# A change to a kernel

A Trainium2 kernel in raw Bass. Each change is traced through the code before it is run; then its result is given, and at the end why.

## The inputs

From the reference program:

~~~python
kernel_name = 'mk_seq_preln_d1_jaxref_r4_61c83c'
_drawn_inputs = setup_inputs
def setup_inputs(seed: int=0):
    np.random.seed(seed)
    _w = jnp.asarray
    def _L0_attn_setup():
        import jax, jax.numpy as jnp
        import numpy as np
        D_MODEL = 256
        N_HEADS = 16
        D_HEAD = D_MODEL // N_HEADS
        B, T = (2, 512)
        EPS = 1e-05
        key = jax.random.key(seed)
        ks = jax.random.split(key, 5)
        s = 1.0 / np.sqrt(D_MODEL)
        return {'x': jax.random.normal(ks[0], (B, T, D_MODEL), dtype=jnp.float32), 'W_q': jax.random.normal(ks[1], (D_MODEL, D_MODEL), dtype=jnp.float32) * s, 'W_k': jax.random.normal(ks[2], (D_MODEL, D_MODEL), dtype=jnp.float32) * s, 'W_v': jax.random.normal(ks[3], (D_MODEL, D_MODEL), dtype=jnp.float32) * s, 'W_o': jax.random.normal(ks[4], (D_MODEL, D_MODEL), dtype=jnp.float32) * s, 'gn_weight': jnp.ones((D_MODEL,), dtype=jnp.float32), 'gn_bias': jnp.zeros((D_MODEL,), dtype=jnp.float32)}
    _L0_attn_in = _L0_attn_setup()
    def _L0_ffn_setup():
        import jax, jax.numpy as jnp
        import numpy as np
        E = 8
        TOPK = 2
        PRIME = 11
        HASH_OFF = 7919
        N_SHARED = 1
        key = jax.random.key(seed)
        ks = jax.random.split(key, 8)
        B, T, C, Hs, Hr = (4, 2048, 256, 512, 256)
        sc = lambda k, shape, fan: jax.random.normal(k, shape, jnp.float32) * fan ** (-0.5)
        return {'x': jax.random.normal(ks[0], (B, T, C), jnp.float32), 't_emb': jax.random.normal(ks[1], (B, C), jnp.float32), 'sw1': sc(ks[2], (C, Hs), C), 'sb1': jnp.zeros((Hs,), jnp.float32), 'sw3': sc(ks[3], (C, Hs), C), 'sb3': jnp.zeros((Hs,), jnp.float32), 'sw2': sc(ks[4], (Hs, C), Hs), 'sb2': jnp.zeros((C,), jnp.float32), 'w1': sc(ks[5], (E, C, Hr), C), 'b1': jnp.zeros((E, Hr), jnp.float32), 'w2': sc(ks[6], (E, Hr, C), Hr), 'b2': jnp.zeros((E, C), jnp.float32)}
    _L0_ffn_in = _L0_ffn_setup()
    _d = {'L0_attn_x': _L0_attn_in['x'], 'L0_attn_W_q': _L0_attn_in['W_q'], 'L0_attn_W_k': _L0_attn_in['W_k'], 'L0_attn_W_v': _L0_attn_in['W_v'], 'L0_attn_W_o': _L0_attn_in['W_o'], 'L0_attn_gn_weight': _L0_attn_in['gn_weight'], 'L0_attn_gn_bias': _L0_attn_in['gn_bias'], 'L0_ffn_t_emb': _L0_ffn_in['t_emb'], 'L0_ffn_sw1': _L0_ffn_in['sw1'], 'L0_ffn_sb1': _L0_ffn_in['sb1'], 'L0_ffn_sw3': _L0_ffn_in['sw3'], 'L0_ffn_sb3': _L0_ffn_in['sb3'], 'L0_ffn_sw2': _L0_ffn_in['sw2'], 'L0_ffn_sb2': _L0_ffn_in['sb2'], 'L0_ffn_w1': _L0_ffn_in['w1'], 'L0_ffn_b1': _L0_ffn_in['b1'], 'L0_ffn_w2': _L0_ffn_in['w2'], 'L0_ffn_b2': _L0_ffn_in['b2']}
    _x0 = _d['L0_attn_x']
    _d['L0_attn_x'] = jax.random.normal(jax.random.fold_in(jax.random.key(seed), 1), (4, 1024, 256), dtype=_x0.dtype)
    del _x0
    return _d
def setup_inputs(seed=0):
    import zlib
    import numpy as np
    out = dict(_drawn_inputs(seed))
    spreads = {'L0_attn_gn_weight': (1.0, 0.2),
     'L0_attn_gn_bias': (0.0, 0.1),
     'L0_ffn_sb1': (0.0, 0.375),
     'L0_ffn_sb3': (0.0, 0.393),
     'L0_ffn_sb2': (0.0, 0.1),
     'L0_ffn_b1': (0.0, 0.503),
     'L0_ffn_b2': (0.0, 0.341)}
    factors = {}
    for name, (base, spread) in spreads.items():
        noise = np.random.default_rng([zlib.crc32(name.encode()), seed]).standard_normal(out[name].shape)
        drawn = base * np.exp(spread * noise) if base else spread * noise
        out[name] = jnp.asarray(drawn.astype(out[name].dtype))
    for name, factor in factors.items():
        out[name] = (out[name] * factor).astype(out[name].dtype)
    return out
~~~

## The kernel

This version passes the check below. Parts that the changes do not touch are left out, as marked.

~~~python
import itertools
from contextlib import ExitStack
import concourse.bass as bass
from concourse import mybir
F32 = mybir.dt.float32
F32R = mybir.dt.float32r
ALU = mybir.AluOpType
ACT = mybir.ActivationFunctionType
P = 128
NBATCH, T, D = 4, 1024, 256
CB = D // P
NH, DH = 16, 16
EPS = 1e-5
SUPER = 256
NSUP = T // SUPER
PARTS = NBATCH * NSUP
TILES = SUPER // P
CH = 64
CPS = SUPER // CH
CPB = T // CH
GROUPS = NH * DH // P
PAIRS = 4
NE = 8
HS, HR = 512, 256
MS, MR = HS // P, HR // P
HALF = T // 2
WARM_UP = (5, 2)
# ... lines 28 to 33 stand in the diff
MASK_W = 3 * P + CH + 4
class SplitWeight:
    def __init__(self, nc, ctx, name, shape, lo_first=False):
        if not lo_first:
            self.hi = ctx.enter_context(nc.sbuf_tensor(name + "_hi", shape, F32R))
        with nc.sbuf_tensor(name + "_raw", shape, F32) as self.raw:
            pass
        self.lo = ctx.enter_context(nc.sbuf_tensor(name + "_lo", shape, F32R))
        if lo_first:
            self.hi = ctx.enter_context(nc.sbuf_tensor(name + "_hi", shape, F32R))
    def flat(self, part, first=0, end=None):
        a = part[:, first:end]
        return a.rearrange("p a b -> p (a b)") if len(a.shape) == 3 else a.rearrange("p a b c -> p (a b c)")
class JoinedWeight:
    def __init__(self, nc, ctx, name, shape):
        p, n, *rest = shape
        with ExitStack() as at:
            at.enter_context(nc.sbuf_tensor(name + "_before", shape, F32))
            self.raw = at.enter_context(nc.sbuf_tensor(name + "_raw", shape, F32))
        self.both = ctx.enter_context(nc.sbuf_tensor(name + "_both", [p, 2 * n, *rest], F32R))
        self.hi, self.lo = self.both[:, 0:n], self.both[:, n:2 * n]
def moe_retention(nc, xa, xs, wattn, gnw, gnb, sw1, sw3, sw2, w1, w2, sb1, sb3, b1, sb2, b2, decay, masks, out):
    bias_dram = nc.dram_tensor("bias_scratch", [NE, D], F32).ap()
    x1_dram = nc.dram_tensor("x1_scratch", [NBATCH, P, NE * D], F32).ap()
    last = NBATCH - 1
    with ExitStack() as ctx:
        def sem(name):
            return ctx.enter_context(nc.semaphore(name))
        banks = [ctx.enter_context(nc.psum_tensor(f"bank{i}", [P, 512], F32)) for i in range(8)]
        p_bank, y_bank = banks[0:4], banks[4]
        a_bank, b_bank, c_bank = banks[5:8]
        last_out_bank = (c_bank, p_bank[2], y_bank, p_bank[3])
        h1_bank, h3_bank = (a_bank, p_bank[0]), (b_bank, p_bank[1])
        t2_bank = (b_bank, a_bank, p_bank[0], p_bank[1])
        e_bank, o_bank = (p_bank[2], p_bank[3], a_bank, b_bank), (y_bank, c_bank)
        def sb(name, shape, dt=F32, stack=ctx):
            return stack.enter_context(nc.sbuf_tensor(name, shape, dt))
        sw1_split = SplitWeight(nc, ctx, "sw1", [P, CB, HS])
        sw3_split = SplitWeight(nc, ctx, "sw3", [P, CB, HS])
        sw2_split = JoinedWeight(nc, ctx, "sw2", [P, MS, D])
# ... lines 74 to 89 left out
        s1b = sb("s1b", [P, MS])
        s3b = sb("s3b", [P, MS])
        r1b = sb("r1b", [P, NE, MR])
        slot_bias = sb("slot_bias", [P, NE, D])
# ... lines 94 to 97 left out
        with ExitStack() as phase1:
# ... lines 99 to 106 left out
            state = [sb_1(f"state{i}", [P, GROUPS, CPS + 1, 32]) for i in range(2)]
            qT = [sb_1(f"qT{i}", [P, GROUPS, SUPER]) for i in range(2)]
            keo = sb_1("keo", [P, CPS, GROUPS, 2, CH])
            kexp = sb_1("kexp", [P, CPS, GROUPS * PAIRS, 32])
            vexp = [sb_1(f"vexp{i}", [P, CPS, GROUPS * PAIRS, 32]) for i in range(2)]
            pm = [sb_1(f"pm{p}", [P, CPS * GROUPS, CH]) for p in range(PAIRS)]
            yhi, ylo = [None] * 2, [None] * 2
            for i in range(2):
                yhi[i] = sb_1(f"yhi{i}", [P, GROUPS, NE, P], F32R)
                if i:
                    with nc.sbuf_tensor("slot_scratch", [P, 3, D], F32) as slot_scratch:
# ... lines 118 to 130 left out
        ghi0 = sb("ghi0", [P, MS, HALF], F32R)
        glo0 = sb("glo0", [P, MS, HALF], F32R)
        xr = sb("xr", [P, NE, D])
        ghi = [ghi0, sb("ghi1", [P, MS, HALF], F32R)]
        glo = [glo0, sb("glo1", [P, MS, HALF], F32R)]
# ... lines 136 to 138 left out
        def const(name):
            return msk[:, slice(*MASK_COLS[name])]
        def slots_of_y():
            return y_bank[:].rearrange("p (g n s) -> p g s n", g=GROUPS, s=NE)
# ... lines 143 to 158 left out
        sc_done, pm_ready, y_done, yhi_ready, ylo_ready, y_stats = (
            sem(n) for n in ("sc_done", "pm_ready", "y_done", "yhi_ready", "ylo_ready", "y_stats"))
# ... lines 161 to 167 left out
        c2_landed, bias_landed, xr_landed, stored = (sem(n) for n in ("c2_landed", "bias_landed", "xr_landed", "stored"))
        xl_landed = [sem(f"xl{i}_landed") for i in range(2)]
        bias_part, bias_stored, slots_landed = sem("bias_part"), sem("bias_stored"), sem("slots_landed")
# ... lines 171 to 176 left out
        o_half = sem("o_half")
        e_done, gelu_ready, ehi_ready, elo_ready, slot_done, biased, o_ready = (
            sem(n) for n in ("e_done", "gelu_ready", "ehi_ready", "elo_ready", "slot_done", "biased", "o_ready"))
        block = ctx.enter_context(nc.Block())
        def ffn_piece(i):
            if i < 2:
                return (sw1_split, sw3_split)[i], slice(0, CB)
            if i == 6:
                return sw2_split, slice(0, MS)
            w, n = (w1_split, i - 2) if i < 6 else (w2_split, i - 7)
            return w, slice(2 * n, 2 * n + 2)
        @block.sync
        def _(sp):
            def load_x(h):
                if h >= NSUP:
                    sp.wait_ge(t_done, h - NSUP + 1)
                sp.dma_start(xin[h % NSUP][:], xa[h]).then_inc(x_landed[h % NSUP], 16)
            def load_ffn(i, half):
                w, at = ffn_piece(i)
                n = (at.stop - at.start) // 2
                at = slice(at.start + n * half, at.start + n * (half + 1))
                src = (sw1, sw3, w1, w1, w1, w1, sw2, w2, w2, w2, w2)[i]
                sp.dma_start(w.raw[:, at], src[:, at]).then_inc(ffn_landed[i], 16)
            def slots_of(x, j):
                return x.rearrange("p (s d) -> p s d", s=NE)[:, 2 * j:2 * j + 2, :]
            def store_x1(b, j):
                sp.wait_ge(x1_ready, b * 4 + (j + 1))
                sp.dma_start(slots_of(x1_dram[b], j), xres[:, 2 * j:2 * j + 2, :]).then_inc(x1_stored[j], 16)
            def next_xres(b, j):
                if b:
                    sp.wait_ge(x1_stored[j], b * 16)
                sp.dma_start(xres[:, 2 * j:2 * j + 2, :], slots_of(xs[b], j)).then_inc(xres_landed[j], 16)
# ... lines 209 to 219 stand in the diff
            load_x(0)
            sp.dma_start(msk[:], masks).then_inc(msk_landed, 16)
            load_x(1)
            sp.dma_start(dec[:], decay).then_inc(dec_landed, 16)
            load_x(2)
            load_x(3)
            sp.dma_start(gn_w[:], gnw).then_inc(gn_landed, 16)
            sp.dma_start(gn_b[:], gnb).then_inc(gn_landed, 16)
            load_x(4)
            load_ffn(0, 0)
            load_ffn(0, 1)
            load_x(5)
            load_ffn(1, 0)
            load_ffn(1, 1)
            sp.dma_start(bias_in[:, 0, :], b2).then_inc(bias_landed, 16)
            sp.dma_start(bias_in[1:NE, 1, :], b2[0:NE - 1]).then_inc(bias_landed, 16)
            sp.dma_start(bias_in[0:1, 1, :], b2[NE - 1:NE]).then_inc(bias_landed, 16)
            sp.dma_start(bias_in[:, 2, :], sb2.partition_broadcast(NE)).then_inc(bias_landed, 16)
            sp.dma_start(wo_raw[:], wattn[:, 3]).then_inc(w_landed[3], 16)
            for dst, src in ((s1b, sb1), (s3b, sb3), (r1b, b1)):
                sp.dma_start(dst[:], src).then_inc(c2_landed, 16)
            def step(h):
                b, s = h // NSUP, h % NSUP
                sp.wait_ge(sc_done, h + 1)
# ... lines 244 to 247 left out
                if h in LOAD_STEPS:
                    load_ffn(2 + LOAD_STEPS.index(h), 0)
                sp.wait_ge(s_done, h + 1)
# ... lines 251 to 254 left out
                if h in LOAD_STEPS:
                    load_ffn(2 + LOAD_STEPS.index(h), 1)
                sp.wait_ge(y_done, h + 1)
# ... lines 258 to 262 left out
                if h == 3:
                    sp.wait_ge(bias_part, 4)
                    sp.dma_start(bias_dram, bias_in[:, 0, :]).then_inc(bias_stored, 16)
                if h == 10:
                    sp.wait_ge(bias_stored, 16)
                if h in (10, 14):
                    load_slot_bias((h - 10) // 2)
                    load_slot_bias((h - 10) // 2 + 1)
                if h + 3 <= PARTS:
                    sp.wait_ge(t_done, h + 3)
                if h + 6 < PARTS:
                    load_x(h + 6)
                if h == 11:
                    load_xl(0, 0)
                if h == 13:
                    load_xl(0, 1)
            for h in range(PARTS):
                step(h)
            sp.dma_start(xr[:], x1_dram[0]).then_inc(xr_landed, 16)
            for j in (2, 3):
                store_x1(last - 1, j)
            for j in range(4):
                next_xres(last, j)
            sp.wait_ge(t2_done, 4)
            for half in range(2):
                load_xl(1, half)
            for j in range(4):
                store_x1(last, j)
# ... lines 291 to 304 stand in the diff
            def split_product(o, w, x, first=True, last=True):
                n = len(w)
                for c in range(n):
                    for j, (l, r) in enumerate(((0, 0), (1, 0), (0, 1))):
                        mm = nc.tensor.matmul(o, w[c][l], x[c][r], start=first and c == 0 and j == 0,
                                              stop=last and c == n - 1 and j == 2)
                return mm
            def wide_product(o, x, w):
                n = len(w)
                for c in range(n):
                    hi, lo = x[c]
                    nc.tensor.matmul(o.rearrange("p (k d) -> p k d", k=2), hi, w[c], start=c == 0, stop=c == n - 1, skip_group_check=True)
                    mm = nc.tensor.matmul(o[:, 0:D], lo, w[c][:, 0, :], start=False, stop=c == n - 1, skip_group_check=True)
                return mm
            def transpose_x(h):
                pe.wait_ge(xn_ready, h + 1)
                if h:
                    pe.wait_ge(qT_ready, h)
                for c in range(CB):
                    for t in range(TILES):
                        mm = nc.tensor.transpose(b_bank[:, c * SUPER + t * P:c * SUPER + (t + 1) * P],
                                                 xin[h % NSUP][:, t, c * P:(c + 1) * P], ident)
                mm.then_inc(t_done, 1)
            def project_v(h):
# ... lines 329 to 332 left out
                for t in range(TILES):
                    w = [(xhi[:, c, t * P:(t + 1) * P], xlo[:, c, t * P:(t + 1) * P]) for c in range(CB)]
                    mm = split_product(a_bank[:, t * D:(t + 1) * D], w, [(wqkv_split.hi[:, 2, c, :], wqkv_split.lo[:, 2, c, :]) for c in range(CB)])
                mm.then_inc(v_done, 1)
            def project_channels(bank, i, done):
                x = [(xhi[:, c, :], xlo[:, c, :]) for c in range(CB)]
                for g in range(GROUPS):
                    w = [(wqkv_split.hi[:, i, c, g * P:(g + 1) * P], wqkv_split.lo[:, i, c, g * P:(g + 1) * P]) for c in range(CB)]
                    mm = split_product(bank[:, g * SUPER:(g + 1) * SUPER], w, x)
                mm.then_inc(done, 1)
# ... lines 343 to 353 left out
            def k_by_tokens(h):
                pe.wait_ge(kT_ready, h + 1)
                for t in range(TILES):
                    for g in range(GROUPS):
                        o = (t * GROUPS + g) * P
                        mm = nc.tensor.transpose(c_bank[:, o:o + P], kT[:, g, t * P:(t + 1) * P], ident)
                mm.then_inc(kt_done, 1)
            def scores(h):
# ... lines 362 to 369 left out
                    pe.wait_ge(x1_ready, (b - 1) * 4 + 2)
                elif b > 1:
                    pe.wait_ge(x1_ready, (b - 1) * 4)
                for c in range(CPS):
                    for g in range(GROUPS):
                        o = (c * GROUPS + g) * CH
                        for p in range(PAIRS):
                            at = slice(32 * p, 32 * p + 32)
                            mm = nc.tensor.matmul(p_bank[p][:, o:o + CH], keo[at, c, g, :, :],
                                                  qT[h % 2][at, g, c * CH:(c + 1) * CH], start=True, stop=True)
                mm.then_inc(sc_done, 1)
            def state_sums(h):
                pe.wait_ge(kexp_copied, h + 1)
                pe.wait_ge(v_copied, h + 1)
                for c in range(CPS):
                    n = 2 - c % 2
                    for g in range(GROUPS):
                        o = (g * CPS + c) * 32
                        for p in range(PAIRS):
                            r = g * PAIRS + p
                            mm = nc.tensor.matmul(a_bank[32 * p:32 * p + 32, o:o + n * 32].rearrange("p (n e) -> p n e", n=n),
# ... lines 391 to 399 stand in the diff
                    for g in range(GROUPS):
# ... lines 401 to 417 stand in the diff
            def head_vars(b, bank):
                pe.wait_ge(gn_e, b + 1)
                nc.tensor.matmul(bank[:, 8:8 + GROUPS], headmean, y_e[:], start=True, stop=True).then_inc(gn_var, 1)
            def output_bias(b, bank):
                pe.wait_ge(bb_ready, b + 1)
                for c in range(CB):
                    mm = nc.tensor.matmul(bank[:, 0:D], y_bb[:, c, :], wo_raw[:, c, :], start=(c == 0), stop=(c == CB - 1))
                mm.then_inc(ob_done, 1)
            def output(b, j, bank):
                if j == 0:
                    pe.wait_ge(ylo_ready, (b + 1) * NSUP)
                    pe.wait_ge(wolo_ready, b + 1)
                for i in range(2):
                    w = [(yhi[b % 2][:, c, 2 * j + i, :], ylo[b % 2][:, c, 2 * j + i, :]) for c in range(CB)]
                    mm = split_product(bank[:, i * D:(i + 1) * D], w, [(wo_hi[:, c, :], wo_lo[:, c, :]) for c in range(CB)])
                mm.then_inc(o_done, 1)
            def step(h):
                b, s = h // NSUP, h % NSUP
                if h == 0:
                    project_k(1)
                state_sums(h)
                if 0 < h < PARTS - 1:
                    project_k(h + 1)
                if b and s == 0:
                    pe.wait_ge(pm_ready, h * PAIRS + 1)
                    head_means(b - 1, p_bank[0])
                if h + 1 < PARTS:
                    project_q(h + 1)
                else:
# ... lines 447 to 461 stand in the diff
                    pe.wait_ge(pm_ready, h * PAIRS + 2)
                    output_bias(b - 1, p_bank[1])
                if b and s >= 2 and h + 1 < PARTS:
                    for j in range(2 * (s - 2), 2 * (s - 2) + 2):
                        pe.wait_ge(pm_ready, h * PAIRS + (j + 1))
                        output(b - 1, j, p_bank[j])
                if h + 1 < PARTS:
                    k_by_tokens(h + 1)
                    project_v(h + 1)
                    if h + 2 < PARTS:
                        transpose_x(h + 2)
                    scores(h + 1)
            def transpose_x2(j):
                half, c = j // CB, j % CB
                if c == 0:
                    pe.wait_ge(xn2_ready, half + 1)
                for t in range(4):
                    mm = nc.tensor.transpose(t2_bank[j][:, t * P:(t + 1) * P],
                                             xl[:, 4 * half + t, c * P:(c + 1) * P], ident)
                mm.then_inc(t2_done, 1)
            def shared(b, i):
                half, m = i // MS, i % MS
                if i == 0:
                    pe.wait_ge(x2lo_ready, b * 4 + 2)
                elif i == MS:
# ... lines 487 to 493 left out
            def expert(b, q):
# ... lines 495 to 501 left out
                for m in range(MR):
                    w = [(w1_split.hi[:, e, c, m * P:(m + 1) * P], w1_split.lo[:, e, c, m * P:(m + 1) * P]) for c in range(CB)]
                    mm = split_product(e_bank[q % 4][:, m * 2 * P:(m + 1) * 2 * P], w, x)
                mm.then_inc(e_done, 1)
            def slot(b, s):
                if s in (0, 4):
                    pe.wait_ge(glo_ready, b * 8 + (s + 4))
                if s >= 2:
                    pe.wait_ge(o_ready, b * NE + (s - 1))
                half, at = s // 4, slice(s % 4 * P, (s % 4 + 1) * P)
                g = [(ghi[half][:, m, at], glo[half][:, m, at]) for m in range(MS)]
                w = [sw2_split.both[:, m::MS, :] for m in range(MS)]
# ... lines 514 to 522 left out
            def experts(b):
                for q in range(3):
                    expert(b, q)
                for q in range(3, NE):
                    expert(b, q)
                    slot(b, q - 3)
                for i in range(NE - 3, NE):
                    slot(b, i)
# ... lines 531 to 545 left out
            for h in range(PARTS):
# ... lines 547 to 550 left out
            head_means(last, c_bank)
            shared(0, 1)
            head_vars(last, c_bank)
            shared(0, 2)
            shared(0, 3)
            pe.wait_ge(x1_ready, last * 4)
            output_bias(last, p_bank[3])
            for j in range(4):
                if j == 3:
                    pe.wait_ge(ob_copied, NBATCH)
                output(last, j, last_out_bank[j])
            for i in range(MS, 2 * MS):
# ... lines 563 to 565 left out
            with pe.Fori(0, last) as b:
                experts(b)
                for i in range(2 * MS):
                    shared(b + 1, i)
            experts(last)
        @block.scalar
        def _(act):
# ... lines 573 to 595 left out
            def high_y(h):
                b, s = h // NSUP, h % NSUP
                act.wait_ge(y_done, h + 1)
# ... lines 599 to 614 left out
            def high_ffn(i):
                w, at = ffn_piece(i)
                act.wait_ge(ffn_landed[i], 32)
                if i >= 6:
                    nc.scalar.activation(w.raw[:, at], w.raw[:, at], ACT.Copy, scale=0.5 if i == 6 else 0.25).then_inc(ffn_scaled, 1)
                    act.wait_ge(ffn_scaled, i - 5)
                nc.scalar.activation(w.hi[:, at], w.raw[:, at], ACT.Copy).then_inc(ffn_hi, 1)
            def step(h):
# ... lines 623 to 625 left out
                if h + 1 < PARTS:
# ... lines 627 to 633 left out
                if h + 1 < PARTS:
                    copy_k(h + 1)
                    copy_v(h + 1)
                if h + 2 < PARTS:
                    high_x(h + 2)
                if h in HIGH_STEPS:
                    high_ffn(HIGH_STEPS.index(h))
# ... lines 641 to 652 left out
            def silu(b, i):
                m = i % MS
# ... lines 655 to 658 left out
            def high_gate(b, i):
                act.wait_ge(gf_ready, b * 8 + (i + 1))
                nc.scalar.activation(ghi[i // MS][:, i % MS, :], gf[i % 3][:], ACT.Copy).then_inc(ghi_ready, 1)
            def experts(b, more):
                for q in range(NE):
                    e = ORDER[q]
                    act.wait_ge(e_done, b * NE + (q + 1))
                    if q >= 2:
                        act.wait_ge(elo_ready, b * NE + (q - 1))
                    for m in range(MR):
                        ge = nc.scalar.activation(hf[q % 2][:, m, :], e_bank[q % 4][:, m * 2 * P:(m + 1) * 2 * P], ACT.Gelu,
                                                  bias=r1b[:, e, m:m + 1])
                    ge.then_inc(gelu_ready, 1)
                    act.wait_ge(gelu_ready, b * NE + (q + 1))
                    if q >= 4:
                        act.wait_ge(slot_done, b * NE + (q - 2))
                    nc.scalar.activation(ehi[expert_buffer(e)][:], hf[q % 2][:], ACT.Copy).then_inc(ehi_ready, 1)
                    if q == 1:
                        high_gate(b, 2 * MS - 1)
                if more:
                    for j in range(4):
                        high_x2(b + 1, j)
# ... lines 681 to 694 left out
            for h in range(PARTS):
# ... lines 696 to 700 left out
            high_wo(last)
            silu(0, 2)
            silu(0, 3)
            copy_bias(last, p_bank[3])
# ... lines 705 to 710 left out
            with act.Fori(0, last) as b:
                experts(b, True)
                for i in range(2 * MS):
# ... lines 714 to 716 left out
            experts(last, False)
        @block.vector
        def _(dve):
# ... lines 720 to 722 left out
            def ln_sums(h):
# ... lines 724 to 733 left out
                nc.vector.tensor_scalar(ln_ve[:], ln_mv[:, :, 1], EPS, None, ALU.add).then_inc(ln_var, 1)
# ... lines 735 to 748 left out
            def decay_q(h):
                dve.wait_ge(q_done, h + 1)
                nc.vector.tensor_tensor(qT[h % 2][:], b_bank[:].rearrange("p (g t) -> p g t", g=GROUPS), dec[:, 0],
                                        ALU.mult).then_inc(qT_ready, 1)
            def mask_scores(h, pairs):
                dve.wait_ge(sc_done, h + 1)
                for p in pairs:
                    nc.vector.tensor_tensor(pm[p][:], p_bank[p][:].rearrange("p (a i) -> p a i", i=CH),
                                            causal.unsqueeze(1).broadcast_to([P, CPS * GROUPS, CH]), ALU.mult).then_inc(pm_ready, 1)
            def add_state(h):
                b, s = h // NSUP, h % NSUP
                now = state[h % 2]
# ... lines 761 to 764 left out
                else:
                    dve.wait_ge(s_carried, b * (NSUP - 1) + s)
                    nc.vector.tensor_tensor(now[:, :, 1:3, :], sums[:, :, 0:2, :],
                                            now[:, :, 0, :].unsqueeze(2).broadcast_to([P, GROUPS, 2, 32]), ALU.add).then_inc(s_first, 1)
                dve.wait_ge(s_first, h + 1)
                nc.vector.tensor_tensor(now[:, :, 3:5, :], sums[:, :, 2:4, :],
                                        now[:, :, 2, :].unsqueeze(2).broadcast_to([P, GROUPS, 2, 32]), ALU.add).then_inc(s_ready, 1)
            def carry_state(h):
                if h % NSUP == NSUP - 1:
                    return
                now, then = state[h % 2], state[(h + 1) % 2]
# ... lines 776 to 779 left out
            def low_y(h):
                b, s = h // NSUP, h % NSUP
                at = slice(s * (SUPER // NE), (s + 1) * (SUPER // NE))
# ... lines 783 to 785 left out
                nc.vector.tensor_tensor(ylo[b % 2][:, :, :, at], slots_of_y(), yhi[b % 2][:, :, :, at].bitcast(F32),
                                        ALU.subtract).then_inc(ylo_ready, 1)
            def y_sums(h):
                dve.wait_ge(yhi_ready, h + 1)
                for g in range(GROUPS):
                    st = nc.vector.bn_stats(y_st[:, g, h % NSUP, :], y_bank[:, g * SUPER:(g + 1) * SUPER])
                st.then_inc(y_stats, 1)
            def gn_channels(b):
                passed(y_stats, (b + 1) * NSUP)
# ... lines 795 to 797 left out
            def gn_spread(b, bank):
# ... lines 799 to 804 left out
                nc.vector.tensor_tensor(y_e[:], y_dd[:], y_mv[:, :, 1], ALU.add).then_inc(gn_e, 1)
            def gn_eps(b, bank):
                dve.wait_ge(gn_var, b + 1)
                nc.vector.tensor_scalar(y_ve[:], bank[:, 8:8 + GROUPS], EPS, None, ALU.add).then_inc(gn_ve, 1)
# ... lines 809 to 815 left out
            def low_wo(b):
# ... lines 817 to 819 left out
                for c in range(CB):
                    lo = nc.vector.scalar_tensor_tensor(wo_lo[:, c, :], wo_raw[:, c, :], y_a[:, c:c + 1], wo_hi[:, c, :].bitcast(F32),
                                                        ALU.mult, ALU.subtract)
                lo.then_inc(wolo_ready, 1)
            def residual(b, j, bank):
# ... lines 825 to 827 left out
                nc.vector.tensor_tensor(part, bank[:], part, ALU.add).then_inc(x1_ready, 1)
            def step(h):
                b, s = h // NSUP, h % NSUP
                if h + 1 < PARTS:
# ... lines 832 to 838 left out
                else:
# ... lines 840 to 842 left out
                    low_x2(0, 0)
                    low_x2(0, 1)
                    low_x2(0, 2)
                    low_x2(0, 3)
                if b and s == 1:
                    low_wo(b - 1)
                if h + 3 < PARTS:
                    ln_sums(h + 3)
                elif h + 3 == PARTS:
                    ln2_sums(0, 0)
                elif h + 2 == PARTS:
                    ln2_sums(0, 1)
                if b and s == 0:
                    gn_eps(b - 1, p_bank[0])
                if h + 1 == PARTS:
# ... lines 858 to 865 left out
                if h + 3 < PARTS:
                    ln_apply(h + 3)
                else:
                    ln2_apply(0, h + 3 - PARTS)
# ... lines 870 to 872 left out
                if h + 2 < PARTS:
# ... lines 874 to 878 left out
            def ln2_sums(b, half):
                dve.wait_ge(xl_landed[half], (b + 1) * 16)
                for t in range(4):
                    bs = nc.vector.bn_stats(ln2_st[:, t, :], xl[:, 4 * half + t, :])
                bs.then_inc(ln2_stats, 1)
                passed(ln2_stats, b * 2 + (half + 1))
                for t in range(4):
                    ag = nc.vector.bn_aggr(ln2_mv[:, t, :], ln2_st[:, t, :])
                ag.then_inc(ln2_aggr, 1)
                dve.wait_ge(ln2_aggr, b * 2 + (half + 1))
                nc.vector.tensor_scalar(ln2_ve[:], ln2_mv[:, :, 1], EPS, None, ALU.add).then_inc(ln2_var, 1)
            def ln2_apply(b, half):
                dve.wait_ge(ln2_rstd, b * 2 + (half + 1))
                for t in range(4):
                    ts = nc.vector.tensor_scalar(xl[:, 4 * half + t, :], xl[:, 4 * half + t, :], ln2_mv[:, t, 0:1], ln2_r[:, t:t + 1],
                                                 ALU.subtract, ALU.mult)
                ts.then_inc(xn2_ready, 1)
            def turn_x2(b, first, end):
                for n in range(first, end):
# ... lines 898 to 905 left out
            def low_x2(b, j):
                half, c = j // CB, j % CB
                dve.wait_ge(x2hi_ready, b * 4 + (j + 1))
                at = slice(half * HALF, (half + 1) * HALF)
                src = t2_bank[j][:] if isinstance(b, int) and b == 0 else x2t[:, c, at]
                tt = nc.vector.tensor_tensor(x2lo[:, c, at], src, x2hi[:, c, at].bitcast(F32), ALU.subtract)
                if half == 0:
                    tt = nc.vector.tensor_tensor(x2lo[:, c, T:T + P], src[:, 0:P], x2hi[:, c, T:T + P].bitcast(F32), ALU.subtract)
                tt.then_inc(x2lo_ready, 1)
            def gate(b, i):
                m = i % MS
                if i >= 3:
                    dve.wait_ge(glo_ready, b * 8 + (i - 2))
                dve.wait_ge(h3_done, b * 8 + (i + 1))
                dve.wait_ge(sil_ready, b * 8 + (i + 1))
                nc.vector.scalar_tensor_tensor(gf[i % 3][:], h3_bank[i % 2][:], s3b[:, m:m + 1], sil[i % 2][:],
                                               ALU.add, ALU.mult).then_inc(gf_ready, 1)
            def low_gate(b, i):
                half, m = i // MS, i % MS
                dve.wait_ge(ghi_ready, b * 8 + (i + 1))
                nc.vector.tensor_tensor(glo[half][:, m, :], gf[i % 3][:], ghi[half][:, m, :].bitcast(F32),
                                        ALU.subtract).then_inc(glo_ready, 1)
            def low_expert(b, q):
                k = expert_buffer(ORDER[q])
                dve.wait_ge(ehi_ready, b * NE + (q + 1))
# ... lines 931 to 965 stand in the diff
            ln_apply(0)
            def low_w(i):
                lo, raw, hi = (w[:, (1, 0, 2)[i]] for w in (wqkv_split.lo, wqkv_split.raw, wqkv_split.hi))
                dve.wait_ge(whi_ready, i + 1)
                nc.vector.tensor_tensor(lo, raw, hi.bitcast(F32), ALU.subtract).then_inc(wlo_ready, 1)
            low_w(0)
            low_w(1)
            low_x(0)
            low_w(2)
            ln_sums(1)
            ln_apply(1)
            dve.wait_ge(msk_landed, 16)
            dve.wait_ge(dec_landed, 16)
            decay_k(0)
            decay_q(0)
            ln_sums(2)
            low_x(1)
            ln_apply(2)
            dve.wait_ge(gn_landed, 32)
            for h in range(PARTS):
                step(h)
            gate(0, 0)
            gn_spread(last, c_bank)
            low_gate(0, 0)
            gate(0, 1)
            gn_eps(last, c_bank)
            low_gate(0, 1)
            gn_affine(last)
            low_wo(last)
# ... lines 995 to 1013 stand in the diff
            def passed(s, value):
                pool.wait_ge(s, value)
                pool.sem_inc(pool_passed, 1)
            def ln_power(h):
                pool.wait_ge(ln_var, h + 1)
                nc.gpsimd.tensor_tensor(ln_r[:], ln_ve[:], minus_half[:, 0:TILES], ALU.pow).then_inc(ln_rstd, 1)
            def gn_power(b):
                pool.wait_ge(gn_ve, b + 1)
                nc.gpsimd.tensor_tensor(y_r[:], y_ve[:], minus_half[:, 0:GROUPS], ALU.pow).then_inc(gn_rstd, 1)
            def spread_bias(b):
                pool.wait_ge(gn_ready, b + 1)
                if b:
                    pool.wait_ge(ob_done, b)
                nc.gpsimd.tensor_copy(y_bb[:], y_b[:].unsqueeze(2).broadcast_to([P, GROUPS, P])).then_inc(bb_ready, 1)
            def bias_xres(b):
                pool.wait_ge(ob_copied, b + 1)
                for j in range(4):
                    pool.wait_ge(xres_landed[j], (b + 1) * 16)
                    part = xres[:, 2 * j:2 * j + 2, :]
                    nc.gpsimd.tensor_tensor(part, part, o_bias[:].unsqueeze(1).broadcast_to([P, 2, D]), ALU.add).then_inc(xres_biased, 1)
            def low_ffn(i):
                w, at = ffn_piece(i)
                passed(ffn_hi, i + 1)
                nc.gpsimd.tensor_tensor(w.lo[:, at], w.raw[:, at], w.hi[:, at].bitcast(F32), ALU.subtract).then_inc(ffn_lo, 1)
            def step(h):
                b, s = h // NSUP, h % NSUP
                if b and s == 0:
                    gn_power(b - 1)
                if b and s == 1:
                    spread_bias(b - 1)
                if h + 3 < PARTS:
                    ln_power(h + 3)
                if h + 3 >= PARTS and h + 1 < PARTS:
                    ln2_power(0, h + 3 - PARTS)
                if b and s == 0:
                    pool.wait_ge(gn_ready, b)
                elif h + 3 < PARTS:
                    pool.wait_ge(xn_ready, h + 4)
                elif h + 1 < PARTS:
                    pool.wait_ge(xn2_ready, h + 4 - PARTS)
                if h == 1:
                    slot_biases()
                if b and s == 1:
                    bias_xres(b - 1)
                if h in LOW_STEPS:
                    low_ffn(LOW_STEPS.index(h))
# ... lines 1060 to 1071 stand in the diff
                nc.gpsimd.tensor_tensor(at, at, bias_in[:, 1, :], ALU.add).then_inc(bias_part, 1)
                pool.wait_ge(bias_part, 1)
                nc.gpsimd.tensor_scalar(at, at, 0.5, None, ALU.mult).then_inc(bias_part, 1)
                pool.wait_ge(bias_part, 2)
                nc.gpsimd.tensor_tensor(at, at, bias_in[:, 2, :], ALU.add).then_inc(bias_part, 1)
                pool.wait_ge(bias_part, 3)
                nc.gpsimd.tensor_scalar(at, at, 0.5, None, ALU.mult).then_inc(bias_part, 1)
            nc.gpsimd.memset(minus_half[:], -0.5).then_inc(half_set, 1)
            pool.wait_ge(half_set, 1)
            nc.gpsimd.memset(kexp[:], 0.0).then_inc(kexp_cleared, 1)
            for h in range(3):
                ln_power(h)
            for h in range(PARTS):
                step(h)
# ... lines 1086 to 1095 stand in the diff
    time = (np.arange(CH // NE)[:, None] * NE + residue[None, :]).reshape(-1)
    t = (np.arange(CPS)[:, None] * CH + time[None, :]).reshape(-1).astype(np.float64)
    gamma = 1.0 - 2.0 ** (-5.0 - np.arange(NH, dtype=np.float64))
    head = (np.arange(GROUPS)[None, :] * P + np.arange(P)[:, None]) // DH
    decay = np.stack([gamma[head][:, :, None] ** t * DH ** -0.5, gamma[head][:, :, None] ** -t], 1).astype(np.float32)
    masks = np.zeros((P, MASK_W), np.float32)
    own = (np.arange(P)[:, None] // DH == np.arange(P)[None, :] // DH).astype(np.float32)
    masks[:, slice(*MASK_COLS["ident"])] = np.eye(P)
    masks[:, slice(*MASK_COLS["blockmask"])] = own
    masks[:, slice(*MASK_COLS["headmean"])] = own / DH
    masks[:, slice(*MASK_COLS["causal"])] = np.tile(time[None, :] >= time[:, None], (2, 1))
    masks[:, slice(*MASK_COLS["fade"])] = gamma[head] ** SUPER
    masks[:, slice(*MASK_COLS["parity"])] = (np.arange(P)[:, None] // DH % 2) == np.arange(2)[None, :]
    return decay, masks, residue
def kernel(**inputs):
    import numpy as np
    import concourse.bacc as bacc
    from concourse.bass_utils import run_bass_kernel_spmd
    f = {k: np.asarray(v) for k, v in inputs.items()}
    decay, masks, residue = constants()
    def by_partition(w):
        return w.reshape(-1, P, w.shape[-1]).transpose(1, 0, 2)
    x = f["L0_attn_x"].reshape(NBATCH, CPB, CH // NE, NE, D)[:, :, :, residue, :]
    x_chunks = x.reshape(NBATCH * NSUP, TILES, P, D).transpose(0, 2, 1, 3)
    x_slots = x.transpose(0, 3, 1, 2, 4).reshape(NBATCH, NE, P, D).transpose(0, 2, 1, 3).reshape(NBATCH, P, NE * D)
    arrays = {
# ... lines 1122 to 1131 left out
        "sb1": f["L0_ffn_sb1"].reshape(MS, P).T,
        "sb3": f["L0_ffn_sb3"].reshape(MS, P).T,
# ... lines 1134 to 1145 left out
    y = got.reshape(NBATCH, CPB, CH // NE, NE, D)
    return y[:, :, :, np.argsort(residue), :].reshape(NBATCH, T, D)
~~~

## The check

Each version is built for the chip and then run in the instruction-level simulator with its race detector on. The run must end, and the outputs must be finite and agree with the reference within bounds. A version can fail by a data race, a semaphore race, a deadlock, NaN or inf, wrong values, a read of memory that it has not written, or a refusal by the build. The simulator fills memory that was never written with NaN and refuses most reads of bytes that still belong to an earlier tile. The race detector takes semaphore waits and drains, with what follows from them, as order. Queue order serves between TensorE's matmuls and transposes, except in the row-tile case below; on another engine it does not order a compute instruction's write after an earlier compute instruction's read, whatever the distance. It also counts as data races, when nothing orders them, two engines on one PSUM bank and 32-partition quadrant, reads included; two matmuls from different row tiles of one tiling mode into one bank and quadrant; and two Pool instructions in which different Q7 cores both read or both write the same 16 partitions, the cores being counted from each operand's start partition. A wait on an engine's compute instruction covers its earlier compute instructions. Most reads of SBUF or PSUM bytes last written under another tensor's name are refused, padding included.

## Change 1, to the kernel above

~~~diff
--- before.py
+++ after.py
@@ -28,6 +28,7 @@
 ORDER = [NE - 1] + list(range(NE - 1))
 HIGH_STEPS = (0, 1, 2, 3, 4, 6, 7, 8, 10, 11, 12)
 LOAD_STEPS = (0, 1, 2, 3, 4, 5, 6, 7, 9)
+LN2_GATES, BIAS_GATES = (1, 2, 3, 4), (5, 6)
 LOW_STEPS = (2, 3, 4, 6, 7, 8, 10, 11, 12, 14, 15)
 MASK_COLS = dict(ident=(0, P), blockmask=(P, 2 * P), headmean=(2 * P, 3 * P), causal=(3 * P, 3 * P + CH),
                   parity=(3 * P + CH, 3 * P + CH + 2), fade=(3 * P + CH + 2, 3 * P + CH + 4))
@@ -209,11 +210,10 @@
             def load_slot_bias(j):
                 at = slice(2 * j, 2 * j + 2)
                 sp.dma_start(slot_bias[:, at, :], bias_dram[at].partition_broadcast(P)).then_inc(slots_landed, 16)
-            def store(b, ends):
-                for first, end in zip((0,) + ends, ends):
-                    sp.wait_ge(o_ready, b * NE + end)
-                    at = slice(first, end)
-                    sp.dma_start(out[b].rearrange("p (s d) -> p s d", s=NE)[:, at, :], xr[:, at, :]).then_inc(stored, 16)
+            def store(b, first, end):
+                sp.wait_ge(o_ready, b * NE + end)
+                at = slice(first, end)
+                sp.dma_start(out[b].rearrange("p (s d) -> p s d", s=NE)[:, at, :], xr[:, at, :]).then_inc(stored, 16)
             def load_xl(b, half):
                 at = slice(4 * half, 4 * half + 4)
                 sp.dma_start(xl[:, at, :], x1_dram[b].rearrange("p (s d) -> p s d", s=NE)[:, at, :]).then_inc(xl_landed[half], 16)
@@ -291,14 +291,17 @@
             for j in range(4):
                 sp.wait_ge(x1_stored[j], NBATCH * 16)
             for b in range(last):
-                store(b, (4, 8))
-                sp.wait_ge(stored, (b + 1) * 32)
-                sp.dma_start(xr[:], x1_dram[b + 1]).then_inc(xr_landed, 16)
+                store(b, 0, 4)
                 if b + 2 < NBATCH:
                     sp.wait_ge(x2t_ready, (b + 1) * 2)
                     for half in range(2):
                         load_xl(b + 2, half)
-            store(last, (4, 7, 8))
+                store(b, 4, 8)
+                sp.wait_ge(stored, (b + 1) * 32)
+                sp.dma_start(xr[:], x1_dram[b + 1]).then_inc(xr_landed, 16)
+            store(last, 0, 4)
+            store(last, 4, 7)
+            store(last, 7, 8)
             sp.wait_ge(stored, last * 32 + 48)
         @block.tensor
         def _(pe):
@@ -391,9 +394,9 @@
                                                   kexp[:, c, r, :], vexp[h % 2][:, c, r, :].unsqueeze(1).broadcast_to([P, n, 32]),
                                                   start=(c == 0 and g == 0), stop=True, skip_group_check=True)
                 mm.then_inc(s_done, 1)
-            def from_state(h):
+            def from_state(h, opens):
                 pe.wait_ge(s_ready, h + 1)
-                if h:
+                if h and opens:
                     pe.wait_ge(y_stats, h)
                 first = 0 if h % NSUP else 1
                 for c in range(first, CPS):
@@ -401,17 +404,23 @@
                         o = g * SUPER + c * CH
                         for p in range(PAIRS):
                             at = slice(32 * p, 32 * p + 32)
-                            nc.tensor.matmul(y_bank[at, o:o + CH], state[h % 2][at, g, c, :], qT[h % 2][at, g, c * CH:(c + 1) * CH],
-                                             start=(c == first and g == 0), stop=False, skip_group_check=True)
-            def from_scores(h):
+                            mm = nc.tensor.matmul(y_bank[at, o:o + CH], state[h % 2][at, g, c, :], qT[h % 2][at, g, c * CH:(c + 1) * CH],
+                                                  start=(opens and c == first and g == 0), stop=not opens, skip_group_check=True)
+                if not opens:
+                    mm.then_inc(y_done, 1)
+            def from_scores(h, opens):
                 pe.wait_ge(pm_ready, (h + 1) * PAIRS)
+                if h and opens:
+                    pe.wait_ge(y_stats, h)
                 for c in range(CPS):
                     for g in range(GROUPS):
                         o = g * SUPER + c * CH
                         for p in range(PAIRS):
                             mm = nc.tensor.matmul(y_bank[32 * p:32 * p + 32, o:o + CH], vexp[h % 2][:, c, g * PAIRS + p, :],
-                                                  pm[p][:, c * GROUPS + g, :], start=False, stop=True, skip_group_check=True)
-                mm.then_inc(y_done, 1)
+                                                  pm[p][:, c * GROUPS + g, :], start=(opens and c == 0 and g == 0), stop=not opens,
+                                                  skip_group_check=True)
+                if not opens:
+                    mm.then_inc(y_done, 1)
             def head_means(b, bank):
                 pe.wait_ge(gn_aggr, b + 1)
                 nc.tensor.matmul(bank[:, 0:GROUPS], headmean, y_mv[:, :, 0], start=True, stop=True).then_inc(gn_mean, 1)
@@ -447,15 +456,18 @@
                     transpose_x2(0)
                     pe.wait_ge(pm_ready, h * PAIRS + 1)
                     output(b - 1, 2, p_bank[2])
-                from_state(h)
-                if h + 1 == PARTS:
+                if h + 1 < PARTS:
+                    from_scores(h, True)
+                    from_state(h, False)
+                else:
+                    from_state(h, True)
                     transpose_x2(1)
                     pe.wait_ge(pm_ready, h * PAIRS + 2)
                     output(b - 1, 3, p_bank[3])
                     for j in (2, 3):
                         pe.wait_ge(pm_ready, h * PAIRS + (j + 1))
                         transpose_x2(j)
-                from_scores(h)
+                    from_scores(h, False)
                 if b and s == 0:
                     head_vars(b - 1, p_bank[0])
                 if b and s == 1:
@@ -931,35 +943,54 @@
                 nc.vector.tensor_tensor(elo[k][:], hf[q % 2][:], ehi[k][:].bitcast(F32), ALU.subtract).then_inc(elo_ready, 1)
             def add_slot(b, s):
                 if s == 0:
-                    dve.wait_ge(biased, b + 1)
+                    dve.wait_ge(biased, (b + 1) * 2)
                 dve.wait_ge(slot_done, b * NE + (s + 1))
                 nc.vector.tensor_tensor(xr[:, s, :], o_bank[s % 2][:, 0:D], xr[:, s, :], ALU.add).then_inc(o_half, 1)
                 dve.wait_ge(o_half, b * NE + (s + 1))
                 nc.vector.tensor_tensor(xr[:, s, :], o_bank[s % 2][:, D:2 * D], xr[:, s, :], ALU.add).then_inc(o_ready, 1)
             def experts(b, more):
-                runs = itertools.pairwise((0, 4, 6, 11, 16, 21, 26, 32))
+                runs = itertools.pairwise(itertools.accumulate((0, 2, 1, 2, 5, 5, 5, 5, 4, 3)))
                 def turn():
                     if more:
                         turn_x2(b + 1, *next(runs))
                 turn()
                 low_expert(b, 0)
+                turn()
                 low_expert(b, 1)
                 low_gate(b, 2 * MS - 1)
                 turn()
-                for q in range(2, NE - 1):
+                low_expert(b, 2)
+                add_slot(b, 0)
+                for q in range(3, NE - 2):
                     low_expert(b, q)
+                    turn()
                     add_slot(b, q - 2)
-                    turn()
+                low_expert(b, NE - 2)
+                turn()
                 low_expert(b, NE - 1)
+                add_slot(b, NE - 4)
+                turn()
                 add_slot(b, NE - 3)
-                for half in range(2):
-                    if more:
-                        low_x2(b + 1, 2 * half)
-                        low_x2(b + 1, 2 * half + 1)
-                    add_slot(b, NE - 2 + half)
-            def next_ln(b, i):
-                if b < last and i >= MS:
-                    (ln2_sums, ln2_apply)[i % 2](b + 1, (i - MS) // 2)
+                if more:
+                    low_x2(b + 1, 0)
+                    low_x2(b + 1, 1)
+                turn()
+                add_slot(b, NE - 2)
+                if more:
+                    low_x2(b + 1, 2)
+                    low_x2(b + 1, 3)
+                add_slot(b, NE - 1)
+            def beside_gates(b, i):
+                if 0 < b < last and i in LN2_GATES:
+                    n = LN2_GATES.index(i)
+                    (ln2_sums, ln2_apply)[n % 2](b + 1, n // 2)
+                if i in BIAS_GATES:
+                    n = BIAS_GATES.index(i)
+                    if n == 0:
+                        dve.wait_ge(xr_landed, (b + 1) * 16)
+                        dve.wait_ge(slots_landed, 64)
+                    at = slice(4 * n, 4 * n + 4)
+                    nc.vector.tensor_tensor(xr[:, at, :], xr[:, at, :], slot_bias[:, at, :], ALU.add).then_inc(biased, 1)
             for i in range(2):
                 nc.vector.memset(vexp[i][:], 0.0).then_inc(v_cleared, 1)
             ln_sums(0)
@@ -995,19 +1026,25 @@
             gate(0, 2)
             gate(0, 3)
             low_gate(0, 2)
+            ln2_sums(1, 0)
             for j in range(4):
                 residual(last, j, last_out_bank[j])
+            ln2_apply(1, 0)
             for i in range(4, 8):
                 gate(0, i)
                 low_gate(0, i - 1)
-                next_ln(0, i)
+                if i == 4:
+                    ln2_sums(1, 1)
+                if i == 5:
+                    ln2_apply(1, 1)
+                beside_gates(0, i)
             for b in range(last):
                 experts(b, True)
                 for i in range(2 * MS):
                     gate(b + 1, i)
                     if i:
                         low_gate(b + 1, i - 1)
-                    next_ln(b + 1, i)
+                    beside_gates(b + 1, i)
             experts(last, False)
         @block.gpsimd
         def _(pool):
@@ -1060,12 +1097,6 @@
             def ln2_power(b, half):
                 pool.wait_ge(ln2_var, b * 2 + (half + 1))
                 nc.gpsimd.tensor_tensor(ln2_r[:], ln2_ve[:], minus_half[:], ALU.pow).then_inc(ln2_rstd, 1)
-            def experts(b, more):
-                pool.wait_ge(xr_landed, (b + 1) * 16)
-                nc.gpsimd.tensor_tensor(xr[:], xr[:], slot_bias[:], ALU.add).then_inc(biased, 1)
-                if more:
-                    ln2_power(b + 1, 0)
-                    ln2_power(b + 1, 1)
             def slot_biases():
                 pool.wait_ge(bias_landed, 64)
                 at = bias_in[:, 0, :]
@@ -1086,10 +1117,9 @@
             gn_power(last)
             spread_bias(last)
             bias_xres(last)
-            pool.wait_ge(slots_landed, 64)
             with pool.Fori(0, last) as b:
-                experts(b, True)
-            experts(last, False)
+                ln2_power(b + 1, 0)
+                ln2_power(b + 1, 1)
 def constants():
     import numpy as np
     residue = np.array([3 * s % NE for s in range(NE)])
~~~

### Trace

1. Hunks in order.
   - Constants: adds `LN2_GATES` and `BIAS_GATES`.
   - Sync: `store(b, first, end)` becomes one DMA per call.
   - Sync tail: `load_xl(b + 2)` moves between the two stores, and the `xr` reload moves after them.
   - PE: `from_state` and `from_scores` gain `opens`. They touch `y_bank`, `y_done`, `y_stats`, `pm_ready`, `s_ready`.
   - PE step: scores come first except at h = 15.
   - DVE: `biased` counts two per batch, `turn()` has nine runs, `add_slot` and `low_x2` are reordered, and `beside_gates` replaces `next_ln`.
   - DVE tail: `ln2_sums(1, 0)` and `ln2_apply(1, 0)` surround the residuals.
   - Pool: `experts` goes; its `xr` bias add moves to DVE and the loop keeps only `ln2_power`.

2. Does the opening matmul clear correctly? In `from_scores(h, True)` the flag is `start=(opens and c == 0 and g == 0)`, once for each p, and p writes `y_bank[32p:32p+32]`. Each quadrant therefore gets one clear of its whole 2 KiB bank. The Trainium skill's PSUM page says clearing is per bank and written quadrants, and that a later matmul overwrites where the bit is clear and adds where it is set. Columns o = g·256 + c·64 for g 0..1 and c 0..3 cover all 512, so every column is overwritten once. `from_state(h, False)` then adds with start false. At h = 0, 4, 8, 12 it begins at c = 1, so c = 0 holds scores only, as the mathematics wants. At h = 15, `from_state(15, True)` has first = 0, clears at c = 0 and g = 0, and the scores add. Values agree.

3. For s = 0 the c = 0 columns end with stop false. The PSUM page says the last flag has no observable effect, and `skip_group_check=True` stands on each matmul.

4. Is there a row-tile conflict? `from_scores` contracts 128 partitions; `from_state` uses row tile p into quadrant p only. No quadrant of `y_bank` receives two row tiles of one mode.

5. Who protects the previous `y_bank` readers? With `opens`, `from_scores` runs `pe.wait_ge(y_stats, h)` before its first write. The non-opening call follows on PE. `y_stats` comes from `bn_stats`, behind `dve.wait_ge(yhi_ready, h + 1)`, so ScalarE's read is covered. Whether `low_y` is queued before `y_sums` lies in left-out lines; the wait threshold is still the one that guards the opening write.

6. `y_done`: exactly one increment per h, on `from_state` for h = 0..14 and on `from_scores` for h = 15. It is always on the later half, so a wait on it covers both halves' reads of `pm`, `vexp`, `state`, `qT`. Can the swap deadlock? For h < 15 no increment stood between the two old calls, so the same set of waits must be met before the next PE increment. At h = 15 the order is unchanged.

7. Sync tail, b = 0: `store(0,0,4)` waits o_ready 4, then x2t_ready 2, then loads `xl`. `store(0,4,8)` waits 8, then stored 32, then `xr` reloads. Does x2t_ready 2 depend on anything later on sync? Turning batch 1 needs xl for batch 1, loaded earlier after `t2_done`. It does not. b = 1 repeats with 12, 4, 16, 64. b = 2 skips the load. Final: 3·32 + 48 = 144 = three batches of two stores plus three. The `xr` overwrite waits for both stores, as before.

8. `biased`: i = 5 and i = 6 each add one, on slots 0:4 and 4:8. `add_slot(b, 0)` waits 2(b+1): 2, 4, 6, 8. Before the first add, `dve.wait_ge(xr_landed, (b + 1) * 16)` needs 16, 32, 48, 64: one initial load and three reloads. The reload for batch 1 waits only on batch 0's slots, all added in `experts(0)`, before gate(1, 5). `slots_landed` 64 equals four `load_slot_bias` DMAs, so the wait removed from Pool is restored on DVE. Both operands are SBUF, fp32, starting at partition 0, so the DVE instruction is legal with no quadrant mismatch.

9. Layer norm coverage. The tail does (1,0) and (1,1). `beside_gates(1, i)` does batch 2 at i = 1..4, `beside_gates(2, i)` does batch 3, and `b < last` stops batch 3 from asking for more. Pool does `ln2_power` for 1, 2, 3 in the same order. Can `ln2_apply(1, 0)` block Pool? Pool first finishes `bias_xres(last)`, which needs `ob_copied` and `xres_landed`; neither needs DVE work after `low_wo(last)`. `ln2_sums(1, 0)` needs xl_landed[0] = 32, issued after `t2_done` 4, which does not depend on the final residuals. No cycle.

10. Same-engine hazards on `ln2_mv`: `ln2_apply` reads it, then the next `bn_aggr` writes it. Between them stands `passed(ln2_stats, ...)` on a DVE increment later than that read, which covers it. `ln2_st` reuse is covered by the `ln2_aggr` wait, and `ln2_ve` by `ln2_rstd`.

11. Turn counts. The accumulation gives 0, 2, 3, 5, 10, 15, 20, 25, 29, 32: nine pairs. Calls: one at the start, one after expert 0, one after the gate, three in q = 3, 4, 5, one after expert 6, one after `add_slot(4)`, one after two `low_x2`. Nine, so no StopIteration and all 32 pieces run.

12. Does `low_expert(7)` before `add_slot(4)` block? ScalarE at q = 7 waits elo_ready 6 and slot_done 5. Slot 4 on PE needs o_ready 3 and glo_ready 8, both produced earlier. Its left-out expert wait could at most use elo values up to 7 without trouble, since `low_expert(6)` precedes. `e_done` 8 comes after slot 3, which needs o_ready 2. It proceeds.

13. The final turn, pieces 29..31, now follows `low_x2(b + 1, 0)` and `(…, 1)`. These wait x2hi for half 0. Does ScalarE's `high_x2` for j = 0, 1 need all of x2t? Its lines and the increments in `turn_x2` are left out. The count of two per batch (`(b + 1) * 2`), and j // CB choosing the half, fit one increment per half, with half 0 inside pieces 0..15, done by then. If `high_x2` waited for both halves, DVE would stop here. The printed lines show no such wait.

14. Do the other reordered slots remain in count? `add_slot` runs 0, 1, 2, 3, 4, 5, 6, 7 in order, so `o_half` and `o_ready` match the indices; slots 6 and 7 on PE need o_ready 5 and 6, given by `add_slot(4)` and `add_slot(5)` before the `low_x2` waits.

15. Weighing: no printed line shows a fault. The riskiest new access is the DVE bias add on `xr` beside the reload, closed by `dve.wait_ge(xr_landed, (b + 1) * 16)` after `sp.wait_ge(stored, (b + 1) * 32)`. The remaining doubt is a hang through the late ninth turn, in unseen lines. The forecast is a pass.

Verdict before the run: it passes the check (chance of passing: 82 in 100).

### Result

The version passed the check. It also gave the right result on a Trainium2 chip.

## Why change 1 passed

A near version failed with a data race:

~~~text
RaceCondition: Single-core race (core 0)
READ(xr) without proper synchronization with prior op WRITE(xr) which is DVE instruction #515, but this READ is only synchronized with DVE instructions through #514.
Prior Instruction I-5769 : DVE TensorTensor wait:S[o_half]>=5 out=[dt.float32@xr_set+1024:[[2048, 128], [1, 256]]] in=[dt.float32@bank4_set+256:[[512, 128], [1, 256]], dt.float32@xr_set+1024:[[2048, 128], [1, 256]]] op=AluOpType.add  update:S[o_ready]++1
[cut]
~~~

From that version to this one:

~~~diff
--- before.py
+++ after.py
@@ -962,8 +962,10 @@
                 low_expert(b, 2)
                 add_slot(b, 0)
-                for q in range(3, NE - 1):
+                for q in range(3, NE - 2):
                     low_expert(b, q)
                     turn()
                     add_slot(b, q - 2)
+                low_expert(b, NE - 2)
+                turn()
                 low_expert(b, NE - 1)
                 add_slot(b, NE - 4)
~~~

The place where it could most easily have broken is the rewritten slot schedule in DVE's `experts`. `add_slot` updates `xr[:, s, :]` in place, and its first add waits on `slot_done`, not on `o_ready`. Calling it twice for one slot is therefore unordered, and would also add the product twice. Here `range(3, NE - 2)` gives q = 3, 4, 5 and slots 1, 2, 3. `add_slot(b, NE - 4)` then handles slot 4 once, so slots 0 to 7 each run once.

In the near version `range(3, NE - 1)` also ran q = 6, hence `add_slot(b, 4)`, and `add_slot(b, NE - 4)` followed. The message's prior write is the first call's second add: `wait:S[o_half]>=5`, `xr_set+1024` (4·256, slot 4), input `bank4_set+256`, the second half of `y_bank`. The message does not name the reader. It is likely the repeated call's first add: DVE's last relevant wait, `o_half` 5, covers the first half-add, matching "only synchronized with DVE instructions through #514". The deciding rule is that the race detector takes semaphore waits and drains as order; the report shows that DVE's queue order did not serve for this read after a write. The Trainium skill's VectorE page says that the pipeline drain does not make a read by the very next instruction safe, and that one intervening instruction removed the stale read in its measurement. Here `low_expert(b, NE - 1)` stands between the two calls, so the race report rests on the detector's rule; the repeated call would add the product twice in any case.

The trace in hindsight. Step 14 decided it: "`add_slot` runs 0, 1, 2, 3, 4, 5, 6, 7 in order" is precisely what the near version broke. The last step ranked the `xr` bias add as riskiest instead.

Step 8 is false in "waits only on batch 0's slots": on the sync queue the reload for batch 1 also stands behind `sp.wait_ge(x2t_ready, (b + 1) * 2)`, as step 7 itself recounts. Those turns run in `experts(0)` too, so its conclusion stands.

Steps 5, 9, 10, 12 and 13 touch left-out lines: `low_y`'s place, the `shared` and `silu` waits, DVE's `passed`, the expert wait and `high_x2`. The pass settles the doubt over a hang at the ninth turn for this version.

To carry over. When loop iterations are peeled off a schedule of in-place accumulations, list every index the loop and the peeled calls cover and check each occurs once; a repeat here re-reads `xr` with no wait on its last write.
